# A change to a kernel

A Trainium2 kernel in raw Bass. Each change is traced through the code before it is run; then its result is given, and at the end why.

## The inputs

The reference program's inputs, by name, type and shape:

~~~text
x: float32 [6250, 128]
src: int32 [100000]
dst: int32 [100000]
edge_weight: float32 [100000]
L0_gnn_W_pre: float32 [128, 128]
L0_gnn_b_pre: float32 [128]
L0_gnn_W_conv: float32 [3, 128, 128]
L0_gnn_b_conv: float32 [3, 128]
L0_gnn_W_upd: float32 [3, 256, 128]
L0_gnn_b_upd: float32 [3, 128]
L1_gnn_W1: float32 [128, 128]
L1_gnn_b1: float32 [128]
L1_gnn_WA: float32 [128, 128]
L1_gnn_WB: float32 [4, 128]
L1_gnn_W2: float32 [128, 256]
L1_gnn_b2: float32 [128]
L2_gnn_W1: float32 [257, 128]
L2_gnn_b1: float32 [128]
L2_gnn_W2: float32 [128, 128]
L2_gnn_b2: float32 [128]
L2_gnn_U1: float32 [256, 128]
L2_gnn_c1: float32 [128]
L2_gnn_U2: float32 [128, 128]
L2_gnn_c2: float32 [128]
L3_gnn_W_msg: float32 [128, 128]
L3_gnn_b_msg: float32 [128]
L3_gnn_W_att: float32 [256, 1]
L3_gnn_b_att: float32 [1]
L3_gnn_W_ih: float32 [384, 128]
L3_gnn_b_ih: float32 [384]
L3_gnn_W_hh: float32 [384, 128]
L3_gnn_b_hh: float32 [384]
L3_gnn_gamma: float32 [128]
L3_gnn_beta: float32 [128]
~~~

## The kernel

This version passes the check below. Parts that the changes do not touch are left out, as marked.

~~~python
import concourse.bass as bass
from concourse import mybir
from contextlib import ExitStack
D = 128
N = 6250
E = 100000
P = 128
BLOCKS = -(-N // P)
NP_ = BLOCKS * P
TILES = -(-E // P)
GROUP = 4
RING = 16
SLOTS = -(-(TILES + BLOCKS - 1) // RING) * RING
SJ = -(-(SLOTS + GROUP) // P)
SPAD = SJ * P
# ... lines 16 to 23 stand in the diff
MIX = 4
BY_V = (0, 2)
LAG_O = 3
# ... lines 27 to 33 stand in the diff
CHUNK = 2048
CUTS = -(-E // CHUNK) - 1
STRIP = 8
KEYS = BLOCKS * STRIP
STRIPS = (NP_ + CUTS) // STRIP + 1
# ... lines 39 to 53 left out
L1, L2 = 0, 1
# ... lines 55 to 65 left out
ROWS = ["pre", "o1", "o2", "msg"]
# ... lines 67 to 85 left out
UNIT = {unit_: u for u, unit_ in enumerate(UNITS)}
def evacs(u):
    return EVAC[:u + 1].count(EVAC[u])
def gnn(nc, io, out):
    fp32, i32, bf16, fp16 = mybir.dt.float32, mybir.dt.int32, mybir.dt.bfloat16, mybir.dt.float16
    DVE = mybir.EngineType.DVE
    ALU, ACT = mybir.AluOpType, mybir.ActivationFunctionType
    ctx = ExitStack()
    with ctx:
        def sb(name, shape, dt=fp32):
            return ctx.enter_context(nc.sbuf_tensor(name, shape, dt))
        def sem(name):
            return ctx.enter_context(nc.semaphore(name))
# ... lines 99 to 102 left out
        tab1 = dram("tab_L1", [NP_, W_L1])
        tab2 = dram("tab_L2", [NP_, D])
# ... lines 105 to 107 left out
        rows_d = dram("rows_d", [2, SPAD, P], bf16)
        w_d = dram("w_d", [9, SPAD, P], bf16)
        c_d = dram("c_d", [3, D], bf16)
        pl = sb("planes", [P, 6, NP_])
        chunk = lambda p, c: pl[:, p, c * CH:(c + 1) * CH]
        block_of = lambda p, b: pl[:, p, b * P:(b + 1) * P]
        rg = sb("rg", [P, 2624])
        ring = rg[:, 0:RING * W_L1].rearrange("p (r w) -> p r w", w=W_L1)
        onehot = sb("onehot", [P, 2, GROUP, P])
# ... lines 117 to 122 stand in the diff
        real_row = sb("real_row", [P, ABUF, P], bf16)
        att = sb("att", [P, BLOCKS, SIDE])
        cbias = sb("cbias", [P, LAYERS])
        dlLT = sb("dlLT", [P, SPAD])
        blk = sb("blk", [1, SPAD], i32)
        cst = sb("cst", [P, 2 * P])
        slot_id = sb("slot_id", [P, SJ])
        matA = sb("matA", [P, len(MATS_A0), D])
# ... lines 131 to 139 left out
        stat = sb("stat", [P, 5, BLOCKS])
# ... lines 141 to 146 left out
        bsi = sb("bsi", [P, SJ], i32)
        ident, iota = cst[:, 0:P], cst[:, P:2 * P]
# ... lines 149 to 152 left out
        over_blocks = lambda name, k: brow[:, ROWS.index(name), :].rearrange("p (o d) -> p o d", o=1).broadcast_to([P, k, D])
        ps = ctx.enter_context(nc.psum_tensor("ps", [P, 8, 512], fp32))
        flat = ps[:, :, :].rearrange("p b n -> p (b n)")
        unit = lambda u, n=CH: flat[:, (u % 4) * 1024:(u % 4) * 1024 + n]
        ld_first, ld_cst, ld_x, ld_wA, ld_wB, ld_misc = (sem(f"ld_{n}") for n in ("first", "cst", "x", "wA", "wB", "misc"))
# ... lines 158 to 160 left out
        tab_written = sem("tab_written")
# ... lines 162 to 167 left out
        dve_setup = sem("dve_setup")
        node_done = sem("node_done")
        out_A, out_V = sem("out_A"), sem("out_V")
# ... lines 171 to 185 left out
        c_in = [sem(f"c_in{b}") for b in range(ABUF)]
        att_ready, prep_ready, adv_done = sem("att_ready"), sem("prep_ready"), sem("adv_done")
        gate_ready, weighted, pair_done = sem("gate_ready"), sem("weighted"), sem("pair_done")
        turn_in, turned = sem("turn_in"), sem("turned")
# ... lines 190 to 195 stand in the diff
        scaled_ready = sem("scaled_ready")
        scaled_by_v = sem("scaled_by_v")
        sig_ready = sem("sig_ready")
        rows_in = [sem(f"rows_in{q}") for q in range(QPL)]
# ... lines 200 to 217 left out
        out_sem = {"A": out_A, "V": out_V}
# ... lines 219 to 224 left out
        def await_unit(eng, name, c):
            eng.wait_ge(node_done, UNIT[name, c] + 1)
        rows_view = lambda p, w=D: pl[:, p, :].rearrange("p (b d) -> p b d", d=w)
        wide = lambda p, w: pl[:, p:p + 2, :].rearrange("p a n -> p (a n)")[:, 0:BLOCKS * w].rearrange("p (b d) -> p b d", d=w)
# ... lines 229 to 241 left out
        upper, ones = (pl[:, 4, 4 * SPAD + k * P:4 * SPAD + (k + 1) * P] for k in range(2))
        cw = scaled[0:1, 0, 0:2 * D].rearrange("p (c d) -> p c d", c=2)
        cpart = scaled[0:1, 1, 0:2 * D].bitcast(bf16).rearrange("p (c d) -> p c d", c=4)[:, 0:3, :]
        mean = scaled[:, 0, 0:BLOCKS * MIX].rearrange("p (b m) -> p b m", m=MIX)
        mrest = scaled[:, 1, 0:BLOCKS * MIX].rearrange("p (b m) -> p b m", m=MIX)
        mpart = scaled[:, 2, 0:BLOCKS * PARTS * MIX // 2].bitcast(bf16).rearrange("p (b k m) -> p b k m", k=PARTS, m=MIX)
# ... lines 248 to 254 stand in the diff
        hb_parts = [pl[:, 5, 0:half].bitcast(bf16), pl[:, 5, half:NP_].bitcast(bf16), pl[:, 3, 0:half].bitcast(bf16)]
        hb_rest = scaled[:, :, :].rearrange("p a n -> p (a n)")[:, 0:2 * CH].rearrange("p (t n) -> p t n", t=2)
        spare = pl[:, 1, 5 * SJ * P:]
        lead = BPAD + 1
# ... lines 259 to 312 left out
        selT = part(3, half, 0, 1).bitcast(bf16).rearrange("p (t n) -> p t n", t=2)
# ... lines 314 to 320 left out
        def used(p, s):
            return s + (CREDIT + p * SLOTS + 1)
        def added(p, s):
            return s + (CREDIT + p * (SLOTS + 1) + 2)
        def selected(p, q):
            return q + (p * (QUADS + 1) - (1 if p > L2 else 0) + 1)
        def steps_at(engine, at, n, top):
            return nc.values_load_multi_w_load_instructions(
                steps[0:1, bass.ds(at, n)], engines=[engine], min_val=0, max_val=top,
# ... lines 330 to 337 stand in the diff
            return q >= lag if isinstance(it, int) else True
        @block.sync
        def _(sp):
            sp.dma_start(fl[:, :, :], io["ends"]).then_inc(ld_first, 16)
            sp.dma_start(cst[:, :], io["cst"][:, 0:2 * P]).then_inc(ld_cst, 16)
            sp.dma_start(pl[:, 4, 4 * SPAD:4 * SPAD + 2 * P], io["cst"][:, 2 * P:4 * P]).then_inc(ld_cst, 16)
            sp.dma_start(slot_id[:, :], io["cst"][:, 4 * P:4 * P + SJ]).then_inc(ld_cst, 16)
            sp.dma_start(iota_s, io["cst"][:, 4 * P + SJ:4 * P + SJ + SPAD]).then_inc(ld_cst, 16)
            sp.dma_start(rows_view(5), io["x"].rearrange("(b p) d -> p b d", p=P)).then_inc(ld_x, 16)
            sp.dma_start(tiles_i[:, 0, :], io["es_ends"]).then_inc(ld_plan, 16)
            sp.dma_start(firsts_i[:, :], io["firsts"].rearrange("(o k) -> o k", o=1).broadcast_to([P, CUTS])).then_inc(ld_plan, 16)
            sp.dma_start(firsts[:, 0, :], io["first_no"].rearrange("(o k) -> o k", o=1).broadcast_to([P, CUTS])).then_inc(ld_plan, 16)
# ... lines 350 to 353 left out
            sp.dma_start(brow[:, :, :], io["brow"].rearrange("(o r) d -> o r d", o=1).broadcast_to([P, len(ROWS), D])).then_inc(ld_misc, 16)
# ... lines 355 to 358 left out
            sp.dma_start(blk_d[:].rearrange("(j q) -> q j", q=P), bsi[:, :], allow_slow_non_contiguous=True).then_inc(st_blk, 16)
            sp.wait_ge(st_blk, 16)
            sp.dma_start(blk[0:1, :], blk_d[:].rearrange("(o s) -> o s", o=1)).then_inc(ld_blk, 16)
            def table(stage, t, plane, w=D):
                both = pl[:, plane:plane + 2, :].rearrange("p a n -> p (a n)")
                for c in range(CHUNKS):
                    await_out(sp, stage, c)
                    sp.dma_start(dram_rows(t)[:, c * CB:(c + 1) * CB, :],
                                 both[:, c * CB * w:(c + 1) * CB * w].rearrange("p (b d) -> p b d", d=w)).then_inc(tab_written, 16)
            def load_rows(it, q):
                sp.wait_ge(run_ready, it * QPL + q + 1)
# ... lines 370 to 372 left out
                sp.dma_start(w9[0:9, q, :], w_d[:, bass.ds(s0, GROUP), :].rearrange("k g e -> k (g e)")).then_inc(rows_in[q], 16)
# ... lines 374 to 378 left out
            await_unit(sp, "t_keys", 4)
# ... lines 380 to 383 left out
            for s in range(BSLOTS):
# ... lines 385 to 388 left out
                sp.dma_start(A_d[:, bass.ds(rows[b], 1), :], strips[:, b:b + 1, :]).then_inc(strip_out[b], 16)
# ... lines 390 to 394 left out
            for n in range(LAYERS * VB):
# ... lines 396 to 401 left out
                sp.dma_start(real_row[:, n % ABUF, :], real_d[u:u + 1, :].broadcast_to([P, P])).then_inc(a_in[n % ABUF], 16)
                sp.dma_start(a_blk[n % ABUF][:, 0:VB_COLS[u]].rearrange("p (g r) k -> p g (r k)", r=STRIP), A_d[:, u * SPB:u * SPB + k, :]).then_inc(a_in[n % ABUF], 16)
            for c in range(CHUNKS):
                sp.wait_ge(elem, c + 1)
                sp.dma_start(dram_rows(x_keep)[:, c * CB:(c + 1) * CB, :], rows_view(2)[:, c * CB:(c + 1) * CB, :]).then_inc(x_moved, 16)
            table("t1", tab1, 3, W_L1)
            sp.wait_ge(x_moved, 16 * CHUNKS)
            for c in range(CHUNKS):
# ... lines 410 to 412 left out
                sp.dma_start(rows_view(1)[:, c * CB:(c + 1) * CB, :], dram_rows(x_keep)[:, c * CB:(c + 1) * CB, :]).then_inc(x_back, 16)
            sp.dma_start(matA[:, 0:len(MATS_A3), :], io["matsA3"]).then_inc(ld_wA, 16)
            table("t2", tab2, 4)
            sp.wait_ge(tab_written, 16 * CHUNKS * (L2 + 1))
# ... lines 417 to 420 left out
            await_unit(sp, "t3", CHUNKS - 1)
            sp.wait_ge(unlooped, LAYERS * VB)
            for q in range(PAIRS):
                for u in (2 * q, 2 * q + 1):
                    if q >= 2:
                        sp.wait_ge(prep_ready, q - 1)
                    sp.dma_start(real_row[:, u % ABUF, :], real_d[u:u + 1, :].broadcast_to([P, P])).then_inc(real_in[u % ABUF], 16)
# ... lines 428 to 432 left out
            for c in range(CHUNKS):
                await_out(sp, "o3", c)
                sp.dma_start(out.rearrange("(b p) d -> p b d", p=P)[:, c * CB:(c + 1) * CB, :], rows_view(1)[:, c * CB:(c + 1) * CB, :]).then_inc(done, 16)
            sp.wait_ge(done, 16 * CHUNKS)
        @block.gpsimd
        def _(pool):
            pool.wait_ge(dve_setup, 9)
            for j in range(SJ):
                pool.indirect_dma_start(got[:, j, :, :].rearrange("p c e -> p (c e)"), None, io["edges"].rearrange("t c e -> t (c e)"),
                                        bass.IndirectOffsetOnAxis(tsi[:, j:j + 1], 0)).then_inc(ld_slots, 16)
# ... lines 443 to 462 stand in the diff
                        pool.wait_ge(pooled, 3 * c + 2)
# ... lines 464 to 470 stand in the diff
        @block.vector
        def _(dve):
            chain = [0]
            def link(ins):
                chain[0] += 1
                ins.then_inc(dve_setup, 1)
                dve.wait_ge(dve_setup, chain[0])
            def statistics(n, xp, c):
# ... lines 479 to 488 left out
                dve.scalar_tensor_tensor(stat[:, 2, k], stat[:, 1, k], 0.25, stat[:, 2, k], ALU.mult, ALU.add).then_inc(sqrt_in, 1)
            def scales(n, c):
                k = slice(c * CB, (c + 1) * CB)
                dve.wait_ge(sqrt_out, CHUNKS * n + c + 1)
                link(dve.reciprocal(stat[:, 4, k], stat[:, 3, k]))
                dve.tensor_tensor(stat[:, 1, k], stat[:, 0, k], stat[:, 4, k], ALU.mult).then_inc(scales_ready, 1)
            def rows_out(stage, c, plane, bias=None):
                await_unit(dve, stage, c)
                src = unit(UNIT[stage, c]).rearrange("p (b d) -> p b d", d=D)
                dst = rows_view(plane)[:, c * CB:(c + 1) * CB, :]
                if bias is None:
# ... lines 500 to 516 stand in the diff
                dve.tensor_tensor(x, x, unit(UNIT[stage, c]).rearrange("p (b d) -> p b d", d=D), ALU.add).then_inc(out_V, 1)
            def add_and_count(n, stage, plane, c):
                add_chunk(stage, plane, c)
                dve.wait_ge(out_V, evacs(UNIT[stage, c]))
                statistics(n, plane, c)
            def bias_x(src, dst, bias, c):
                return dve.tensor_tensor(rows_view(dst)[:, c * CB:(c + 1) * CB, :], rows_view(src)[:, c * CB:(c + 1) * CB, :],
                                         over_blocks(bias, CB), ALU.add)
# ... lines 525 to 531 left out
            await_unit(dve, "off", 0)
            dve.tensor_copy(SM(2), unit(UNIT["off", 0], SJ)).then_inc(out_V, 1)
            dve.wait_ge(out_V, 1)
# ... lines 535 to 539 left out
            await_unit(dve, "slot", 0)
            dve.tensor_copy(small[:, 3:5, :].rearrange("p c j -> p j c"), unit(UNIT["slot", 0], 2 * SJ).rearrange("p (j c) -> p j c", c=2)).then_inc(out_V, 1)
            dve.wait_ge(out_V, 2)
            link(dve.tensor_scalar(SM(5), SM(3), 1.0, None, ALU.subtract))
            link(dve.tensor_copy(tsi[:, :], SM(5)))
            dve.wait_ge(ld_x, 16)
            for c in range(CHUNKS):
                statistics(0, 5, c)
            for c in range(CHUNKS):
                scales(0, c)
            dve.wait_ge(ld_slots, 32 * SJ)
            link(dve.tensor_copy(gotf, got))
# ... lines 552 to 558 stand in the diff
            link(dve.tensor_tensor(eq, dstf, dnextf, ALU.is_equal))
            link(dve.scalar_tensor_tensor(dlLr, eq, FAR, dlr, ALU.mult, ALU.add))
# ... lines 561 to 567 stand in the diff
            link(dve.tensor_copy(wpart[:, 0], got_w))
            link(dve.tensor_tensor(rest, got_w, wpart[:, 0], ALU.subtract))
            link(dve.tensor_copy(wpart[:, 1], rest))
            link(dve.tensor_tensor(rest, rest, wpart[:, 1], ALU.subtract))
            link(dve.tensor_copy(wpart[:, 2], rest))
            dve.wait_ge(ld_misc, 80)
            link(dve.tensor_copy(cpart[:, 0, :], cw[:, 0, :]))
            link(dve.tensor_tensor(cw[:, 1, :], cw[:, 0, :], cpart[:, 0, :], ALU.subtract))
            link(dve.tensor_copy(cpart[:, 1, :], cw[:, 1, :]))
            link(dve.tensor_tensor(cw[:, 1, :], cw[:, 1, :], cpart[:, 1, :], ALU.subtract))
            link(dve.tensor_copy(cpart[:, 2, :], cw[:, 1, :]))
            for s_, n_ in ((mm_done, CREDIT), (acc_done, CREDIT), (run_ready, QPL), (hid_out, QPL),
                           (msg_done, QPL), (msg_out, QPL), (runT_done, QPL), (runT_out, QPL), (maxed, QPL), (evacuated, BANKS)):
# ... lines 581 to 586 stand in the diff
                return dve.tensor_tensor(onehot[:, t % 2], a, b, ALU.is_equal)
            def add_group(p, it, s, bank, ready):
                first = blocks_at(DVE, it * RING + s)
# ... lines 590 to 596 stand in the diff
                planned_so_far[0] += 1
                ins.then_inc(planned, 1)
                dve.wait_ge(planned, planned_so_far[0])
            def over_edges(t):
                return t.rearrange("p (j o) -> p j o", o=1).broadcast_to([P, BJ, ES])
            await_unit(dve, "fold", 0)
            dve.tensor_copy(matA[:, 1:1 + LAYERS, :], unit(UNIT["fold", 0])[:, 0:LAYERS * D].rearrange("p (l d) -> p l d", d=D))
            dve.tensor_tensor(cbias[:, :], unit(UNIT["fold", 0])[:, LAYERS * D:LAYERS * D + LAYERS],
                              cols[:, COLS.index("u0"):COLS.index("u0") + LAYERS], ALU.add).then_inc(out_V, 1)
            dve.wait_ge(st_slots, 16 * 12)
            for c in range(CHUNKS + 1):
                if c < CHUNKS:
# ... lines 609 to 611 left out
                    dve.tensor_tensor(by_block(hb_rest[:, c % 2, :]), by_block(unit(UNIT["q0", c])), q_rows[0][:, c * CB:(c + 1) * CB, 0, :],
                                      ALU.subtract).then_inc(out_V, 1)
                if c >= 1:
                    cut = slice((c - 1) * CB, c * CB)
                    dve.wait_ge(q_mid, c)
                    dve.tensor_tensor(q_rows[0][:, cut, 2, :], by_block(hb_rest[:, (c - 1) % 2, :]), q_rows[0][:, cut, 1, :], ALU.subtract).then_inc(q_low, 1)
# ... lines 618 to 629 left out
            await_unit(dve, "when", 0)
            dve.tensor_copy(when[:, 0:2, :], unit(UNIT["when", 0], 2 * BJ).rearrange("p (n j) -> p n j", n=2)).then_inc(out_V, 1)
            dve.wait_ge(out_V, evacs(UNIT["when", 0]))
# ... lines 633 to 683 left out
            for s in range(BSLOTS):
                if s % HOTS == 0:
                    dve.wait_ge(counted, BANKS + max(s - HOTS, 0))
                    vals = src_val[:, :, s:s + HOTS].rearrange("p (o h) s -> p o h s", o=1).broadcast_to([P, P, 2, HOTS])
                    dve.tensor_tensor(src_hot[:, s // HOTS % 2].rearrange("p n (h s) -> p n h s", h=2), count_up.rearrange("p n (h s) -> p n h s", h=2),
                                      vals, ALU.is_equal).then_inc(src_ready, 1)
# ... lines 690 to 694 left out
            def unloop(n):
# ... lines 696 to 698 left out
                for j in range(2):
                    if 0 <= u - 1 + j < BLOCKS:
                        at = a_blk[b][:, 0:w, u - 1 + j]
# ... lines 702 to 705 left out
            def next_low(l, b):
                n = l * BLOCKS + b
                to = q_rows[(l + 1) % 2][:, b]
# ... lines 709 to 711 left out
                dve.tensor_tensor(next_left[:, b % 2, :], ps_next(b), to[:, 0, :], ALU.subtract).then_inc(next_rest, 1)
                dve.wait_ge(q_mid, CHUNKS + n + 1)
                dve.tensor_tensor(to[:, 2, :], next_left[:, b % 2, :], to[:, 1, :], ALU.subtract).then_inc(q_low, 1)
            for l in range(LAYERS):
                for u in range(VB + 2):
                    n, w = l * VB + u, VB_COLS[min(u, VB - 1)]
                    if u < VB:
# ... lines 719 to 734 left out
                        dve.tensor_tensor(agg_left[0:w, u % 2, :], agg_sum[0:w, u % 2, 0, :], agg_parts[0:w, u % 4, 0, :], ALU.subtract).then_inc(agg_rest, 1)
                        dve.wait_ge(agg_mid, n + 1)
                        dve.tensor_tensor(agg_parts[0:w, u % 4, 2, :], agg_left[0:w, u % 2, :], agg_parts[0:w, u % 4, 1, :], ALU.subtract).then_inc(agg_low, 1)
                    if l < LAYERS - 1 and u >= 3:
                        next_low(l, u - 3)
            for c in range(CHUNKS + 2):
# ... lines 741 to 743 left out
                    dve.wait_ge(ld_x2, 16)
                if c < CHUNKS:
                    add_and_count(1, "rows2", 5, c)
                if c >= 2:
# ... lines 748 to 796 stand in the diff
            link(dve.tensor_tensor(mrest, mrest, mpart[:, :, 1, :], ALU.subtract))
            dve.tensor_copy(mpart[:, :, 2, :], mrest).then_inc(means_ready, 1)
            for c in range(CHUNKS + LAG_O):
                if c < CHUNKS:
                    for m in range(MIX):
                        await_unit(dve, "mix", MIX * c + m)
                        dve.wait_ge(mixed, MIX * c + m + 1)
                        dve.tensor_tensor(chunk(m, c), chunk(m, c), unit(UNIT["mix", MIX * c + m]), ALU.mult).then_inc(out_V, 1)
                k = c - LAG_O
                if k >= 1:
                    dve.wait_ge(out_V, evacs(UNIT["o1", k - 1]))
# ... lines 808 to 811 left out
            dve.wait_ge(out_V, evacs(UNIT["o1", CHUNKS - 1]))
# ... lines 813 to 815 left out
            dve.memset(pl[:, 0, :], 0.0).then_inc(acc_done, 1)
            for c in range(CHUNKS):
                rows_out("t2", c, 4)
            for c in range(CHUNKS + 1):
                if c < CHUNKS:
# ... lines 821 to 824 left out
                    cut = slice(c * CH, (c + 1) * CH)
                    dve.tensor_tensor(hb_rest[:, c % 2, :], unit(u), hb_parts[0][:, cut], ALU.subtract).then_inc(out_V, 1)
                if c >= 1:
                    cut = slice((c - 1) * CH, c * CH)
                    dve.wait_ge(hb_mid, c)
                    dve.tensor_tensor(hb_parts[2][:, cut], hb_rest[:, (c - 1) % 2, :], hb_parts[1][:, cut], ALU.subtract).then_inc(hb_low, 1)
            def transposed_one_hots(it, q):
                dve.wait_ge(mm_done, used(L2, it * RING + q * GROUP - 2 * GROUP + GROUP - 1))
                dve.wait_ge(rows_in[q % QPL], (it + (q // QPL)) * 32 + 32)
                dve.tensor_scalar(selT[:, q % 2, :], rowbc[:, q % QPL, 0, :], slot_id[:, 0:1], None, ALU.is_equal).then_inc(st_ready, 1)
# ... lines 835 to 839 left out
            def max_step(it, q):
                at = LOOPS if isinstance(it, str) else it
# ... lines 842 to 850 left out
                if stages_of(it, q, 2):
                    one_hots(dlLT, q, at * RING + (q - 2) * GROUP).then_inc(sel_ready, 1)
                if stages_of(it, q, 3):
                    add_group(L2, at, (q - 3) * GROUP, 5 + (q - 3) % 2, lambda: dve.wait_ge(maxed, T + (QPL - 2)))
# ... lines 855 to 947 left out
        def _(act):
# ... lines 949 to 958 left out
            def normalise(n, c, xp, yp):
                act.wait_ge(scales_ready, CHUNKS * n + c + 1)
                for b in range(c * CB, (c + 1) * CB):
                    last = act.activation(rows_view(yp)[:, b, :], rows_view(xp)[:, b, :], ACT.Relu,
                                          scale=stat[:, 4, b:b + 1], bias=stat[:, 1, b:b + 1])
# ... lines 964 to 986 left out
            for c in range(CHUNKS + 1):
                if c < CHUNKS:
                    await_unit(act, "q0", c)
                    act.activation(q_rows[0][:, c * CB:(c + 1) * CB, 0, :], by_block(unit(UNIT["q0", c])), ACT.Copy).then_inc(q_top, 1)
                if c >= 1:
                    await_out(act, "q0", c - 1)
                    act.activation(q_rows[0][:, (c - 1) * CB:c * CB, 1, :], by_block(hb_rest[:, (c - 1) % 2, :]), ACT.Copy).then_inc(q_mid, 1)
            act.wait_ge(q_low, CHUNKS)
            act.wait_ge(ld_row, 16)
            for s in range(BSLOTS):
# ... lines 997 to 1001 left out
                act.activation(strips[:, b, :], flat[:, bass.ds(banks[b], KEYS)], ACT.Copy).then_inc(evacuated, 1)
            def next_top(l, b):
                n = l * BLOCKS + b
                to = q_rows[(l + 1) % 2][:, b]
                act.wait_ge(next_done, n + 1)
                act.activation(to[:, 0, :], ps_next(b), ACT.Copy).then_inc(q_top, 1)
                act.wait_ge(next_rest, n + 1)
                act.activation(to[:, 1, :], next_left[:, b % 2, :], ACT.Copy).then_inc(q_mid, 1)
            for l in range(LAYERS):
                for u in range(VB + 2):
                    n, w = l * VB + u, VB_COLS[min(u, VB - 1)]
                    if u < VB:
# ... lines 1014 to 1016 left out
                        act.activation(agg_parts[0:w, u % 4, 0, :], agg_sum[0:w, u % 2, 0, :], ACT.Copy).then_inc(agg_top, 1)
                        act.wait_ge(agg_rest, n + 1)
                        act.activation(agg_parts[0:w, u % 4, 1, :], agg_left[0:w, u % 2, :], ACT.Copy).then_inc(agg_mid, 1)
                    if 2 <= u < BLOCKS + 2:
                        act.wait_ge(new_done, l * BLOCKS + u - 1)
                        act.activation(block_of(2, u - 2), ps_new(u - 2), ACT.Relu, bias=cbias[:, l:l + 1]).then_inc(new_out, 1)
# ... lines 1023 to 1034 left out
                    out_chunk("H", c, chunk(5, c), ACT.Gelu, "g_b1")
                if c >= 1:
                    out_chunk("G", c - 1, chunk(1, c - 1), ACT.Gelu)
            act.wait_ge(elem, CHUNKS + 1)
            await_unit(act, "t1", CHUNKS - 1)
# ... lines 1040 to 1055 stand in the diff
                if c < CHUNKS:
                    for m in range(MIX):
                        act.activation(chunk(m, c), chunk(m, c), ACT.Gelu).then_inc(mixed, 1)
                    if c == 0:
                        for k in range(CHUNKS):
                            out_chunk("meanT", k, meanT[:, k * CH:(k + 1) * CH], ACT.Copy, rows=PARTS * MIX)
# ... lines 1062 to 1073 left out
            for c in range(CHUNKS + 1):
                if c < CHUNKS:
                    await_unit(act, "hb", c)
                    act.activation(hb_parts[0][:, c * CH:(c + 1) * CH], unit(UNIT["hb", c]), ACT.Copy).then_inc(hb_top, 1)
                if c >= 1:
                    await_out(act, "hb", c - 1)
                    act.activation(hb_parts[1][:, (c - 1) * CH:c * CH], hb_rest[:, (c - 1) % 2, :], ACT.Copy).then_inc(hb_mid, 1)
            def max_step(it, q):
                at = LOOPS if isinstance(it, str) else it
                T = at * QPL + q
                if not isinstance(it, str):
                    act.wait_ge(mm_done, used(L2, at * RING + q * GROUP + GROUP - 1))
                    act.wait_ge(msg_done, T + (QPL - 1))
                    act.activation(hidT[:, q % 2, :], ps[:, q % 2, :], ACT.Relu, bias=col("b1_")).then_inc(hid_out, 1)
                if stages_of(it, q, 1):
                    act.wait_ge(msg_done, T + QPL)
                    act.wait_ge(run_ready, T + (QPL - 1))
                    act.activation(msg, ps[:, 3, :], ACT.Identity, bias=col("b2")).then_inc(msg_out, 1)
                if stages_of(it, q, 2):
                    act.wait_ge(runT_done, T + (QPL - 1))
                    act.wait_ge(maxed, T + (QPL - 2))
                    act.activation(runT[:, :, :], ps[:, 4, :].rearrange("p (g n) -> p g n", g=GROUP), ACT.Copy).then_inc(runT_out, 1)
# ... lines 1096 to 1112 left out
            for q in range(PAIRS + 1):
                for k in range(TWOS if q < PAIRS else AT_AGG[1] + 1):
                    if q < PAIRS:
# ... lines 1116 to 1120 left out
                        for j in range(IN_TWO[k]):
                            last = act.activation(gate[:, t % 4, :, :, j], ps_adv(q).rearrange("p (i n) -> p i n", i=2), ACT.Sigmoid,
                                                  bias=att[:, 2 * k + j, 0:1])
# ... lines 1124 to 1137 left out
            for c in range(CHUNKS):
# ... lines 1139 to 1141 left out
                act.activation(chunk(3, c), chunk(3, c), ACT.Tanh, bias=col("in")).then_inc(gated, 1)
# ... lines 1143 to 1145 left out
            for c in range(CHUNKS):
                act.activation(chunk(3, c), chunk(4, c), ACT.Identity, scale=fin[:, 5:6], bias=fin[:, 7:8]).then_inc(gated, 1)
        @block.tensor
        def _(pe):
# ... lines 1150 to 1153 left out
            pe.matmul(unit(u, SJ), ones, SM(1), start=False, stop=True).then_inc(node_done, 1)
# ... lines 1155 to 1168 left out
            def transposed(stage, c, plane, ready):
                transposes(stage, c, plane, ready).then_inc(node_done, 1)
# ... lines 1171 to 1185 left out
            def product(stage, c, terms, ready):
                u = UNIT[stage, c]
                free_banks(pe, u)
                ready()
                for a, z in ((0, 512), (512, CH)):
                    for n, (mat, plane) in enumerate(terms):
                        last = pe.matmul(unit(u)[:, a:z], mat, chunk(plane, c)[:, a:z], start=(n == 0), stop=(n == len(terms) - 1))
                last.then_inc(node_done, 1)
# ... lines 1194 to 1208 stand in the diff
            for name, src, after in (("t_idx", srcf, 10), ("t_dl", dlr, 18), ("t_dlL", dlLr, 18)):
                pe.wait_ge(dve_setup, LN_STEPS + after)
                u = UNIT[name, 0]
                free_banks(pe, u)
                for j in range(SJ):
                    last = pe.transpose(unit(u, SPAD)[:, j * P:(j + 1) * P], src[:, j, :], ident)
# ... lines 1215 to 1240 left out
            pe.transpose(unit(u, P)[0:VB], vrel[:, :], ident).then_inc(node_done, 1)
# ... lines 1242 to 1251 left out
            pe.matmul(ps[:, BANKS - 1, 0:KEYS], no_weights, key_row, start=True, stop=True).then_inc(counted, BANKS)
# ... lines 1253 to 1305 left out
            for name, c in in_steps(L1_IN):
                if name == "H":
                    product(name, c, [(B("W1"), 4)], lambda: await_out(pe, "ln1", c))
                elif name == "G":
                    product(name, c, [(B("WA"), 5)], lambda: await_out(pe, "H", c))
                else:
                    transposes(name, c, 5, lambda: await_out(pe, "G", c))
# ... lines 1313 to 1330 stand in the diff
                u = UNIT["meanT", c]
                free_banks(pe, u)
                for b in range(CB):
                    last = pe.matmul(unit(u)[0:PARTS * MIX, b * P:(b + 1) * P], mpart[:, c * CB + b, :, :].rearrange("p k m -> p (k m)"),
# ... lines 1335 to 1357 left out
            pe.wait_ge(hb_low, CHUNKS)
            pe.wait_ge(ld_blk, 16)
            def max_step(it, q):
                at = LOOPS if isinstance(it, str) else it
# ... lines 1362 to 1368 stand in the diff
                        s = q * GROUP + g
                        to = ps[:, q % 2, g * P:(g + 1) * P]
# ... lines 1371 to 1377 stand in the diff
                    pe.wait_ge(hid_out, T + QPL)
                    pe.wait_ge(msg_out, T + (QPL - 1))
                    pe.matmul(ps[:, 3, :], B("W2"), hidT[:, (q - 1) % 2, :], start=True, stop=True).then_inc(msg_done, 1)
                if stages_of(it, q, 3):
                    pe.wait_ge(runT_out, T + (QPL - 2))
                    pe.wait_ge(sel_ready, selected(L2, T - 3))
                    pe.wait_ge(acc_done, added(L2, at * RING + (q - 5) * GROUP + GROUP - 1))
# ... lines 1385 to 1401 left out
            for name, c in in_steps(L2_OUT):
                if name == "u":
                    product(name, c, [(B("U1h"), 2), (B("U1a"), 0)], lambda: pe.wait_ge(acc_done, added(L2, SLOTS - 1)))
# ... lines 1405 to 1464 left out
def lay_out(inputs):
# ... lines 1466 to 1471 left out
    dst = np.concatenate([g["dst"], np.full(pad, NP_ - 1, i32)])
    src = np.concatenate([g["src"], np.zeros(pad, i32)])
    far = np.full(1, -1, i32)
# ... lines 1475 to 1525 left out
~~~

## The check

Each version is built for the chip and then run in the instruction-level simulator with its race detector on. The run must end, and the outputs must be finite and agree with the reference within bounds. A version can fail by a data race, a semaphore race, a deadlock, NaN or inf, wrong values, a read of memory that it has not written, or a refusal by the build. The simulator fills memory that was never written with NaN and refuses most reads of bytes that still belong to an earlier tile. The race detector takes semaphore waits and drains, with what follows from them, as order. Queue order serves between TensorE's matmuls and transposes, except in the row-tile case below; on another engine it does not order a compute instruction's write after an earlier compute instruction's read, whatever the distance. It also counts as data races, when nothing orders them, two engines on one PSUM bank and 32-partition quadrant, reads included; two matmuls from different row tiles of one tiling mode into one bank and quadrant; and two Pool instructions in which different Q7 cores both read or both write the same 16 partitions, the cores being counted from each operand's start partition. A wait on an engine's compute instruction covers its earlier compute instructions. Most reads of SBUF or PSUM bytes last written under another tensor's name are refused, padding included.

## Change 1, to the kernel above

~~~diff
--- before.py
+++ after.py
@@ -16,8 +16,12 @@
 TPAD = SJ * P
 QUADS = SLOTS // GROUP
 QPL = RING // GROUP
+MIX_RING = 2 * RING
+MIX_QPL = MIX_RING // GROUP
 CREDIT = RING + GROUP
 LOOPS = SLOTS // RING
+MIX_LOOPS = SLOTS // MIX_RING
+SUM_W = 16
 CB = 7
 CH = CB * P
 CHUNKS = BLOCKS // CB
@@ -27,7 +31,9 @@
 PARTS = 3
 LAYERS = 3
 LN_STEPS = 4 * CHUNKS
-W_L1 = D + 2 * MIX
+W_L1 = D + MIX + 8
+SIDES = 3 * MIX + 1
+SIDE_AT = 2 * (D + MIX)
 SIDE = 4
 ES = 256
 ES_TILES = -(-E // ES)
@@ -117,6 +123,7 @@
         scaled = sb("scaled", [P, 4, MIX * P])
         idxT = sb("idxT", [P, SPAD], i32)
         dlT = sb("dlT", [P, SPAD])
+        iota_b = sb("iota_b", [P, P], bf16)
         firsts = sb("firsts", [P, 2, CUTS])
         firsts_i = sb("firsts_i", [P, CUTS], i32)
         vrel = sb("vrel", [P, VB])
@@ -190,6 +197,7 @@
         split_step, split_done, folded, agg_out = sem("split_step"), sem("split_done"), sem("folded"), sem("agg_out")
         sqrt_in, sqrt_out = sem("sqrt_in"), sem("sqrt_out")
         gathered = [sem(f"gathered{q}") for q in range(QPL)]
+        mix_rows_in = [sem(f"mix_rows_in{q}") for q in range(MIX_QPL)]
         sel_ready = sem("sel_ready")
         mm_done = sem("mm_done")
         acc_done = sem("acc_done")
@@ -248,7 +256,13 @@
         ident_b = scaled[:, 3, 0:P // 2].bitcast(bf16)
         pick_b = scaled[0:PARTS * MIX, 3, P // 2:P // 2 + MIX * P // 2].bitcast(bf16).rearrange("p (m n) -> p m n", m=MIX)
         meanT = pl[0:PARTS * MIX, 4, 0:NP_ // 2].bitcast(bf16)
-        sums = pl[:, 4, :].rearrange("p (b n) -> p b n", n=P)
+        sums = pl[:, 4, 0:BLOCKS * SUM_W].rearrange("p (b n) -> p b n", n=SUM_W)
+        far = pl[:, 4, BLOCKS * SUM_W:BLOCKS * SUM_W + (MIX_RING - RING) * W_L1].rearrange("p (r w) -> p r w", w=W_L1)
+        mix_row = [ring[:, s, :] for s in range(RING)] + [far[:, s, :] for s in range(MIX_RING - RING)]
+        hot_b = onehot[:, :, :, :].rearrange("p a g n -> p (a g n)")[:, 0:GROUP * P].bitcast(bf16).rearrange("p (a g n) -> p a g n", a=2, g=GROUP)
+        dlT_b = dlT[:, 0:SPAD // 2].bitcast(bf16)
+        side_parts = pl[:, 3:5, :].rearrange("p a n -> p (a n)")[:, 0:BLOCKS * W_L1].bitcast(bf16).rearrange("p (b d) -> p b d", d=2 * W_L1)[:, :, SIDE_AT:]
+        side_rest = scaled[:, 1, 0:BLOCKS * MIX].rearrange("p (b m) -> p b m", m=MIX)
         SM = lambda i: small[:, i, :]
         srcf, dstf, dprevf, dnextf = (gotf[:, :, c, :] for c in range(4))
         half = NP_ // 2
@@ -330,8 +344,10 @@
                 skip_runtime_bounds_check_because="the set-up takes banks modulo their number, and rows from the strips and the dummies")[1]
         def blocks_at(engine, slot):
             return nc.values_load_multi_w_load_instructions(
-                blk[0:1, bass.ds(slot, GROUP)], engines=[engine], min_val=0, max_val=NP_ - P,
+                blk[0:1, bass.ds(slot, GROUP)], engines=[engine], min_val=0, max_val=BLOCKS - 1,
                 skip_runtime_bounds_check_because="the set-up clamps them")[1]
+        def block_at(plane, b):
+            return plane.rearrange("p (b n) -> p b n", n=P)[:, bass.ds(b, 1), :].rearrange("p o n -> p (o n)")
         def stages_of(it, q, lag):
             if isinstance(it, str):
                 return q < lag
@@ -443,20 +459,30 @@
             for j in range(SJ):
                 pool.indirect_dma_start(got_w[:, j, :], None, io["weights"],
                                         bass.IndirectOffsetOnAxis(tsi[:, j:j + 1], 0)).then_inc(ld_slots, 16)
-            def gather(p, table, width):
-                pool.wait_ge(tab_written, 16 * CHUNKS * (p + 1))
+            def gather_mix():
+                pool.wait_ge(tab_written, 16 * CHUNKS * (L1 + 1))
+                for t in range(QUADS):
+                    j = t % MIX_QPL
+                    if t >= MIX_QPL:
+                        pool.wait_ge(mm_done, used(L1, t * GROUP + GROUP - 1 - MIX_RING))
+                    for g in range(GROUP):
+                        at = t * GROUP + g
+                        pool.indirect_dma_start(mix_row[j * GROUP + g], None, tab1[:, :],
+                                                bass.IndirectOffsetOnAxis(idxT[:, at:at + 1], 0)).then_inc(mix_rows_in[j], 16)
+            def gather_max():
+                pool.wait_ge(tab_written, 16 * CHUNKS * (L2 + 1))
                 for t in range(QUADS):
                     q = t % QPL
-                    pool.wait_ge(mm_done, used(p, t * GROUP + GROUP - 1 - RING))
+                    pool.wait_ge(mm_done, used(L2, t * GROUP + GROUP - 1 - RING))
                     for g in range(GROUP):
                         at = t * GROUP + g
-                        pool.indirect_dma_start(ring[:, q * GROUP + g, 0:width], None, table[:, :],
+                        pool.indirect_dma_start(ring[:, q * GROUP + g, 0:D], None, tab2[:, :],
                                                 bass.IndirectOffsetOnAxis(idxT[:, at:at + 1], 0)).then_inc(gathered[q], 16)
             pool.wait_ge(planned, PLAN_TILES)
             for j in range(BJ):
                 pool.indirect_dma_start(got2[:, j, :, :].rearrange("p c e -> p (c e)"), None, io["pairs"],
                                         bass.IndirectOffsetOnAxis(when_i[:, 0, j:j + 1], 0)).then_inc(ld_pairs, 16)
-            gather(L1, tab1, W_L1)
+            gather_mix()
             for c in range(CHUNKS):
                 for n, (a, b, m) in enumerate(((0, 1, 1), (2, 3, 3), (0, 2, None))):
                     if m is None:
@@ -464,7 +490,7 @@
                     else:
                         await_out(pool, "mix", MIX * c + m)
                     pool.tensor_tensor(chunk(a, c), chunk(a, c), chunk(b, c), ALU.add).then_inc(pooled, 1)
-            gather(L2, tab2, D)
+            gather_max()
             for c in range(CHUNKS):
                 pool.wait_ge(gated, c + 1)
                 pool.tensor_tensor(chunk(4, c), chunk(2, c), chunk(3, c), ALU.subtract).then_inc(pooled, 1)
@@ -500,17 +526,17 @@
                     dve.tensor_copy(dst, src).then_inc(out_V, 1)
                 else:
                     dve.tensor_tensor(dst, src, over_blocks(bias, CB), ALU.add).then_inc(out_V, 1)
-            def wide_out(stage, c, plane, w, bias):
-                both = wide(plane, w)
-                await_unit(dve, stage, c)
-                src = unit(UNIT[stage, c], CH).rearrange("p (b d) -> p b d", d=D)
-                dst = both[:, c * CB:(c + 1) * CB, 0:D]
-                if bias is None:
-                    dve.tensor_copy(dst, src)
-                else:
-                    dve.tensor_tensor(dst, src, over_blocks(bias, CB), ALU.add)
-                dve.tensor_copy(both[:, c * CB:(c + 1) * CB, D:D + 4],
-                                unit(UNIT[stage, c], CH + 4 * CB)[:, CH:].rearrange("p (b d) -> p b d", d=4)).then_inc(out_V, 1)
+            def mix_table(c):
+                both = wide(3, W_L1)
+                k = slice(c * CB, (c + 1) * CB)
+                await_unit(dve, "t1", c)
+                dve.tensor_copy(both[:, k, 0:D], unit(UNIT["t1", c], CH).rearrange("p (b d) -> p b d", d=D))
+                mixers = unit(UNIT["t1", c], CH + MIX * CB)[:, CH:].rearrange("p (b m) -> p b m", m=MIX)
+                dve.tensor_copy(both[:, k, D:D + MIX], mixers)
+                link(dve.tensor_copy(side_parts[:, k, 0:MIX], mixers))
+                link(dve.tensor_tensor(side_rest[:, k, :], mixers, side_parts[:, k, 0:MIX], ALU.subtract))
+                link(dve.tensor_copy(side_parts[:, k, MIX:2 * MIX], side_rest[:, k, :]))
+                dve.tensor_tensor(side_parts[:, k, 2 * MIX:3 * MIX], side_rest[:, k, :], side_parts[:, k, MIX:2 * MIX], ALU.subtract).then_inc(out_V, 1)
             def add_chunk(stage, plane, c):
                 await_unit(dve, stage, c)
                 x = rows_view(plane)[:, c * CB:(c + 1) * CB, :]
@@ -552,7 +578,7 @@
             link(dve.tensor_scalar(bsi[:, :], got[:, :, 1, P - 1], 7, None, ALU.arith_shift_right))
             link(dve.tensor_tensor(SM(6), SM(4), bsi[:, :], ALU.subtract))
             link(dve.scalar_tensor_tensor(SM(7), slot_id[:, :], 1.0, SM(6), ALU.add, ALU.subtract))
-            link(dve.tensor_scalar(bsi[:, :], SM(7), float(BLOCKS - 1), float(P), ALU.min, ALU.mult))
+            link(dve.tensor_scalar(bsi[:, :], SM(7), float(BLOCKS - 1), None, ALU.min))
             link(dve.tensor_scalar(SM(8), SM(7), float(P), None, ALU.mult))
             first = small[:, 8:9, :].rearrange("p o j -> p j o").broadcast_to([P, SJ, P])
             link(dve.tensor_tensor(dlr, dstf, first, ALU.subtract))
@@ -561,7 +587,8 @@
             await_unit(dve, "t_idx", 0)
             dve.tensor_copy(idxT[:, :], unit(UNIT["t_idx", 0], SPAD)).then_inc(out_V, 1)
             await_unit(dve, "t_dl", 0)
-            dve.tensor_copy(dlT[:, :], unit(UNIT["t_dl", 0], SPAD)).then_inc(out_V, 1)
+            dve.tensor_copy(iota_b[:, :], iota)
+            dve.tensor_copy(dlT_b, unit(UNIT["t_dl", 0], SPAD)).then_inc(out_V, 1)
             link(dve.tensor_tensor(eq, dstf, dprevf, ALU.not_equal))
             link(dve.tensor_scalar(rr[:, :, 1, :], eq, LOW, None, ALU.mult))
             link(dve.tensor_copy(rr[:, :, 0, :], dlr))
@@ -581,6 +608,10 @@
                 dve.sem_inc(s_, n_)
             for s_ in strip_out:
                 dve.sem_inc(s_, 16)
+            def mix_hots(t, first_slot):
+                a = iota_b[:, :].rearrange("p (o n) -> p o n", o=1).broadcast_to([P, GROUP, P])
+                b = dlT_b[:, bass.ds(first_slot, GROUP)].rearrange("p (g o) -> p g o", o=1).broadcast_to([P, GROUP, P])
+                return dve.tensor_tensor(hot_b[:, t % 2], a, b, ALU.is_equal)
             def one_hots(dl, t, first_slot):
                 a = iota.rearrange("p (o n) -> p o n", o=1).broadcast_to([P, GROUP, P])
                 b = dl[:, bass.ds(first_slot, GROUP)].rearrange("p (g o) -> p g o", o=1).broadcast_to([P, GROUP, P])
@@ -590,7 +621,7 @@
                 ready()
                 for g in range(GROUP):
                     dve.wait_ge(acc_done, added(p, it * RING + (s + g - 1)))
-                    at = pl[:, 0, bass.ds(first[g], P)]
+                    at = block_at(pl[:, 0, :], first[g])
                     dve.tensor_tensor(at, at, ps[:, bank, g * P:(g + 1) * P], ALU.add).then_inc(acc_done, 1)
             planned_so_far = [0]
             def step(ins):
@@ -748,49 +779,51 @@
                     bias_x(5, 2, "o1", c - 2).then_inc(elem, 1)
             dve.memset(pl[:, 0, :], 0.0).then_inc(elem, 1)
             await_unit(dve, "t1", 0)
-            dve.memset(wide(3, W_L1)[:, :, D + MIX:W_L1], 1.0)
-            for c in range(CHUNKS):
-                wide_out("t1", c, 3, W_L1, None)
+            dve.memset(side_parts, 1.0)
+            for c in range(CHUNKS):
+                mix_table(c)
             dve.wait_ge(x_moved, 16 * CHUNKS)
             dve.memset(pl[:, 2, :], 0.0)
             await_out(dve, "t1", CHUNKS - 1)
-            one_hots(dlT, 0, 0).then_inc(sel_ready, 1)
+            mix_hots(0, 0).then_inc(sel_ready, 1)
             dve.wait_ge(tab_written, 16 * CHUNKS * (L1 + 1))
-            dve.memset(pl[:, 4, :], 0.0).then_inc(acc_done, 1)
+            dve.memset(sums, 0.0).then_inc(acc_done, 1)
             dve.wait_ge(zeroed, 2)
-            def scale_last(it, q, g):
+            def scale_last(it, j, g):
                 if g == 0:
-                    dve.wait_ge(gathered[q % QPL], (it + q // QPL) * (16 * GROUP) + 16 * GROUP * (L1 * LOOPS + 1))
-                    dve.wait_ge(sel_ready, selected(L1, it * QPL + q))
-                s = (q % QPL) * GROUP + g
-                dve.tensor_scalar(scaled[:, g, (MIX - 1) * P:MIX * P], onehot[:, q % 2, g, :], ring[:, s, D + MIX - 1:D + MIX], None,
+                    dve.wait_ge(mix_rows_in[j % MIX_QPL], (it + j // MIX_QPL) * (16 * GROUP) + 16 * GROUP)
+                    dve.wait_ge(sel_ready, selected(L1, it * MIX_QPL + j))
+                s = (j % MIX_QPL) * GROUP + g
+                dve.tensor_scalar(scaled[:, g, (MIX - 1) * P:MIX * P], hot_b[:, j % 2, g, :], mix_row[s][:, D + MIX - 1:D + MIX], None,
                                   ALU.mult).then_inc(scaled_by_v, 1)
-            def mix_step(it, q, more=True):
-                one_hots(dlT, q + 1, it * RING + (q + 1) * GROUP).then_inc(sel_ready, 1)
-                first = blocks_at(DVE, it * RING + q * GROUP)
+            def mix_step(it, j, more=True):
+                mix_hots(j + 1, it * MIX_RING + (j + 1) * GROUP).then_inc(sel_ready, 1)
+                first = blocks_at(DVE, it * MIX_RING + j * GROUP)
                 for g in range(GROUP):
-                    s = q * GROUP + g
-                    dve.wait_ge(mm_done, used(L1, it * RING + s))
-                    dve.wait_ge(acc_done, added(L1, it * RING + s - 1))
-                    at = pl[:, 4, bass.ds(first[g], MIX + 1)]
-                    dve.tensor_tensor(at, at, ps[:, 2 * (s % 4) + 1, 0:MIX + 1], ALU.add)
-                    at = pl[:, 0:MIX, bass.ds(first[g], P)]
-                    dve.tensor_tensor(at, at, ps[:, 2 * (s % 4), :].rearrange("p (m n) -> p m n", n=P), ALU.add).then_inc(acc_done, 1)
+                    s = j * GROUP + g
+                    dve.wait_ge(mm_done, used(L1, it * MIX_RING + s))
+                    dve.wait_ge(acc_done, added(L1, it * MIX_RING + s - 1))
+                    at = sums[:, bass.ds(first[g], 1), 0:SIDES]
+                    dve.tensor_tensor(at, at, ps[:, 2 * g + 1, 0:SIDES].rearrange("p (o n) -> p o n", o=1), ALU.add)
+                    at = pl[:, 0:MIX, :].rearrange("p m (b n) -> p m b n", n=P)[:, :, bass.ds(first[g], 1), :]
+                    dve.tensor_tensor(at, at, ps[:, 2 * g, :].rearrange("p (m o n) -> p m o n", o=1, n=P), ALU.add).then_inc(acc_done, 1)
                     if more and g in BY_V:
-                        scale_last(it, q + 1, g)
+                        scale_last(it, j + 1, g)
             for g in BY_V:
                 scale_last(0, 0, g)
-            with dve.Fori(0, LOOPS - 1) as i:
-                for q in range(QPL):
-                    mix_step(i, q)
-            for q in range(QPL):
-                mix_step(LOOPS - 1, q, more=q < QPL - 1)
+            with dve.Fori(0, MIX_LOOPS - 1) as i:
+                for j in range(MIX_QPL):
+                    mix_step(i, j)
+            for j in range(MIX_QPL):
+                mix_step(MIX_LOOPS - 1, j, more=j < MIX_QPL - 1)
             dve.wait_ge(acc_done, added(L1, SLOTS - 1))
             dve.tensor_copy(ident_b, ident)
             dve.tensor_copy(pick_b, pick[:, :, :])
-            link(dve.tensor_scalar(stat[:, 3, :], sums[:, :, MIX], 1.0, None, ALU.max))
+            dve.tensor_tensor(mrest, sums[:, :, MIX:2 * MIX], sums[:, :, 2 * MIX:3 * MIX], ALU.add)
+            link(dve.tensor_scalar(stat[:, 3, :], sums[:, :, 3 * MIX], 1.0, None, ALU.max))
+            link(dve.tensor_tensor(mrest, mrest, sums[:, :, 0:MIX], ALU.add))
             link(dve.reciprocal(stat[:, 4], stat[:, 3]))
-            link(dve.tensor_tensor(mean, sums[:, :, 0:MIX], stat[:, 4, :].rearrange("p (b o) -> p b o", o=1).broadcast_to([P, BLOCKS, MIX]), ALU.mult))
+            link(dve.tensor_tensor(mean, mrest, stat[:, 4, :].rearrange("p (b o) -> p b o", o=1).broadcast_to([P, BLOCKS, MIX]), ALU.mult))
             link(dve.tensor_copy(mpart[:, :, 0, :], mean))
             link(dve.tensor_tensor(mrest, mean, mpart[:, :, 0, :], ALU.subtract))
             link(dve.tensor_copy(mpart[:, :, 1, :], mrest))
@@ -1040,16 +1073,16 @@
             act.activation(pl[:, 1, :], pl[:, 0, :], ACT.Copy).then_inc(zeroed, 1)
             act.wait_ge(tab_written, 16 * CHUNKS * (L1 + 1))
             act.activation(pl[:, 3, :], pl[:, 0, :], ACT.Copy).then_inc(zeroed, 1)
-            with act.Fori(0, LOOPS) as i:
-                for q in range(QPL):
-                    act.wait_ge(gathered[q], i * (16 * GROUP) + 16 * GROUP * (L1 * LOOPS + 1))
-                    act.wait_ge(sel_ready, selected(L1, i * QPL + q))
+            with act.Fori(0, MIX_LOOPS) as i:
+                for j in range(MIX_QPL):
+                    act.wait_ge(mix_rows_in[j], i * (16 * GROUP) + 16 * GROUP)
+                    act.wait_ge(sel_ready, selected(L1, i * MIX_QPL + j))
                     for g in range(GROUP):
-                        s = q * GROUP + g
-                        act.wait_ge(mm_done, used(L1, i * RING + s - 4))
+                        s = j * GROUP + g
+                        act.wait_ge(mm_done, used(L1, i * MIX_RING + s - 4))
                         for m in range(MIX - 1 if g in BY_V else MIX):
-                            last = act.activation(scaled[:, s % 4, m * P:(m + 1) * P], onehot[:, q % 2, g, :], ACT.Copy,
-                                                  scale=ring[:, s, D + m:D + m + 1])
+                            last = act.activation(scaled[:, g, m * P:(m + 1) * P], hot_b[:, j % 2, g, :], ACT.Copy,
+                                                  scale=mix_row[s][:, D + m:D + m + 1])
                         last.then_inc(scaled_ready, 1)
             act.wait_ge(acc_done, added(L1, SLOTS - 1))
             for c in range(CHUNKS + 2):
@@ -1194,15 +1227,6 @@
             def settled(*stages):
                 for stage in stages:
                     await_out(pe, stage, CHUNKS - 1)
-            def sum_edges(p):
-                with pe.Fori(0, LOOPS) as i:
-                    for q in range(QPL):
-                        pe.wait_ge(gathered[q], i * (16 * GROUP) + 16 * GROUP * (p * LOOPS + 1))
-                        pe.wait_ge(sel_ready, selected(p, i * QPL + q))
-                        pe.wait_ge(acc_done, added(p, i * RING + (q - 2) * GROUP + GROUP - 1))
-                        for g in range(GROUP):
-                            last = pe.matmul(ps[:, q % 2, g * P:(g + 1) * P], ring[:, q * GROUP + g, 0:D], onehot[:, q % 2, g, :], start=True, stop=True)
-                        last.then_inc(mm_done, GROUP)
             pe.wait_ge(ld_wA, 16)
             for c in range(CHUNKS):
                 transposed("ln0", c, 0, lambda: pe.wait_ge(normed, c + 1))
@@ -1313,18 +1337,19 @@
                     four_more(UNIT[name, c], c, 1, side[:, 0, :]).then_inc(node_done, 1)
             settled("t1")
             pe.wait_ge(acc_done, added(L1, -1))
-            with pe.Fori(0, LOOPS) as i:
-                for q in range(QPL):
-                    pe.wait_ge(gathered[q], i * (16 * GROUP) + 16 * GROUP * (L1 * LOOPS + 1))
-                    pe.wait_ge(sel_ready, selected(L1, i * QPL + q))
+            with pe.Fori(0, MIX_LOOPS) as i:
+                for j in range(MIX_QPL):
+                    pe.wait_ge(mix_rows_in[j], i * (16 * GROUP) + 16 * GROUP)
+                    pe.wait_ge(sel_ready, selected(L1, i * MIX_QPL + j))
                     for g in range(GROUP):
-                        s = q * GROUP + g
-                        pe.wait_ge(scaled_ready, i * RING + s + 1)
+                        s = j * GROUP + g
+                        pe.wait_ge(scaled_ready, i * MIX_RING + s + 1)
                         if g in BY_V:
-                            pe.wait_ge(scaled_by_v, i * (QPL * len(BY_V)) + q * len(BY_V) + BY_V.index(g) + 1)
-                        pe.wait_ge(acc_done, added(L1, i * RING + s - 4))
-                        pe.matmul(ps[:, 2 * (s % 4) + 1, 0:MIX + 1], onehot[:, q % 2, g, :], ring[:, s, D:D + MIX + 1], start=True, stop=True)
-                        pe.matmul(ps[:, 2 * (s % 4), :], ring[:, s, 0:D], scaled[:, s % 4, :], start=True, stop=True).then_inc(mm_done, 1)
+                            pe.wait_ge(scaled_by_v, i * (MIX_QPL * len(BY_V)) + j * len(BY_V) + BY_V.index(g) + 1)
+                        pe.wait_ge(acc_done, added(L1, i * MIX_RING + s - 4))
+                        sides = mix_row[s][:, D + MIX:W_L1].bitcast(bf16)[:, 0:SIDES]
+                        pe.matmul(ps[:, 2 * g + 1, 0:SIDES], hot_b[:, j % 2, g, :], sides, start=True, stop=True)
+                        pe.matmul(ps[:, 2 * g, :], mix_row[s][:, 0:D], scaled[:, g, :], start=True, stop=True).then_inc(mm_done, 1)
             pe.wait_ge(acc_done, added(L1, SLOTS - 1))
             pe.wait_ge(means_ready, 1)
             for c in range(CHUNKS):
@@ -1362,7 +1387,7 @@
                 T = at * QPL + q
                 if not isinstance(it, str):
                     first = blocks_at(mybir.EngineType.PE, at * RING + q * GROUP)
-                    pe.wait_ge(gathered[q], at * (16 * GROUP) + 16 * GROUP * (L2 * LOOPS + 1))
+                    pe.wait_ge(gathered[q], at * (16 * GROUP) + 16 * GROUP)
                     pe.wait_ge(st_ready, T + 1)
                     pe.wait_ge(hid_out, T + (QPL - 1))
                     for g in range(GROUP):
@@ -1371,7 +1396,7 @@
                         cut = slice(g * P, (g + 1) * P)
                         pe.matmul(to, ring[:, s, 0:D], ident, start=True, stop=False)
                         for k in range(PARTS):
-                            pe.matmul(to, hb_parts[k][:, bass.ds(first[g], P)], selT[:, q % 2, cut], start=False, stop=False)
+                            pe.matmul(to, block_at(hb_parts[k], first[g]), selT[:, q % 2, cut], start=False, stop=False)
                         last = pe.matmul(to, c9[:, :], w9[0:9, q, cut], start=False, stop=True)
                     last.then_inc(mm_done, GROUP)
                 if stages_of(it, q, 1):
~~~

### Trace

1. The diff, hunk by hunk.
 - Constants: MIX_RING=32, MIX_QPL=8, MIX_LOOPS=832/32=26, SUM_W=16, W_L1=140, SIDES=13, SIDE_AT=264.
 - Tensors and semaphores: `iota_b` and eight `mix_rows_in`.
 - Views: `sums` shrinks to 784 floats of plane 4. `far`, `mix_row`, `hot_b`, `dlT_b`, `side_parts` and `side_rest` are new.
 - `blocks_at` now yields block numbers, and `block_at` slices by block.
 - Pool: `gather` splits into `gather_mix` and `gather_max`.
 - Vector: `mix_table` replaces `wide_out`; `bsi` loses its factor of P; `iota_b` and `dlT_b` are written; `mix_hots`, `add_group`, the memsets, the mix loop and the mean sums change.
 - Scalar: the mix loop runs 26 x 8 groups.
 - Tensor: `sum_edges` is removed, the mix loop changes, and the max step uses new gather counts and `block_at`.

2. Sizes. BLOCKS=49, NP_=6272, SLOTS=832, SPAD=896, QUADS=208. 832 is a multiple of 32, so 26 trips are exact. `ring` takes 16*140=2240 of the 2624 floats in `rg`. `far` is 784..3024 of plane 4. The table is 49*140=6860 floats, so its tail in plane 4 is 0..588, below `far`; the constants at 3584 lie above it. `hot_b` is 512 floats of the 1024 in `onehot`. Other aliases of `rg` are left out.

3. Do the first gathers into `far` overwrite something live? `pool.wait_ge(tab_written, 16 * CHUNKS * (L1 + 1))` follows every "t1" evacuation, hence the earlier PE reads of plane 4 for "H". The table tail is disjoint, and the shrunken `dve.memset(sums, 0.0)` no longer touches `far`. No conflict appears there.

4. Gather reuse. Group t=8 waits `used(L1, 3)`=24, which is the credit 20 plus slots 0..3. Group 207 waits used(L1, 799)=820, so slots 796..799 are finished, the last occupants of its rows 28..31. Vector and Scalar reads of those rows precede the matmul, through `scaled_by_v` and `scaled_ready`. Each semaphore gets 4*16=64 per trip, and the wait is i*64+64; the next increments depend on the matmul that follows those waits. The counts hold at trips 0, 13 and 25.

5. Loop counts. `sel_ready` is 1 at the start plus 208, or 209, which is QUADS+1 as `selected(L2, ...)` expects. `scaled_by_v` gets 2 per group, against i*16+j*2+index+1. The last lookahead reads `dlT_b` at 832..835, inside 896. `mm_done` ends at 852 and `acc_done` at 853, where the L2 formulas start.

6. Is `hot_b` rewritten too soon? `mix_hots(j + 1)` writes the half used by group j-1. The previous mix step already waited `used(L1, ...)` for all four slots of that group, and those matmuls waited for both scalers. The eight-group loop keeps the parity. The rewrite comes after every reader.

7. Operands. `hot_b` and `sides` are both bf16; the other matmul is fp32 by fp32. The sides end at column 13, inside bank 2g+1; the 512 products fill bank 2g. `at` has three free dimensions and one PSUM input, and the Trainium skill's scalar-operand page gives the two-tensor layout three 3-D patterns. "t1" reads 896+28=924 columns of 1024. Legal as far as printed lines show.

8. Block numbers. `bsi` is clipped to 48, and max_val=BLOCKS-1. Slicing the 49-block views of 128 columns by one block gives the old offset, the block number times 128. `SM(8)` still multiplies by P for the local destinations. `gathered` now starts at zero in L2, and its wait is at*64+64; `sum_edges` took only its own waits with it. Those agree.

9. New values. `iota_b` and the local numbers up to 127 are exact in bf16. The side columns are three parts of four mixers and a one; the mean adds high, middle and low and divides by column 12. `tensor_tensor(mrest, ...)` without a link is covered by the linked `stat` instruction after it, before `mrest` is read again.

10. `mix_table` for c=0, in issue order: `dve.memset(side_parts, 1.0)`, which has no increment and writes 16 bf16 columns of all 49 blocks. Then come `await_unit(dve, "t1", 0)`, the copy to 0:D, the copy to D:D+MIX, and `link(dve.tensor_copy(side_parts[:, k, 0:MIX], mixers))`. Does the last one write bytes of the memset? Yes: blocks 0..6, side columns 0..3, bytes 528..535 of each 560-byte row.

11. What orders these two writes? `link` waits after its own instruction, not before it. `await_unit` waits on `node_done`, which the PE raised for "t1" chunk 0 and which was already waited before the memset. The two intervening copies have no wait. No drain stands between. The first wait that covers the memset is the one after the overlapping copy. The old `wide_out` wrote D:D+4 against a memset of D+MIX:W_L1, which were disjoint, so the overlap is new.

12. Does Vector queue order serve? The check takes waits and drains as order and grants queue order to TensorE only. The Trainium skill's VectorE page describes the pipeline flush as a start-to-start gap, not a data-visibility fence. It measures stale reads, and does not say that two writes are safe. The second and third parts, and chunks 1..6, come after a link wait that covers the memset. Exactly one pair stays unordered, on every schedule.

13. The remaining places. `side_rest` is in `scaled[:, 1]`; Scalar's next writes there come after `sel_ready`, which follows the table. `meanT` overwrites `sums` and `far` only after `means_ready`. Neither raises a further fault.

14. Weighing. The counts, shapes and gather hazards close. The unordered pair of Vector writes, `memset(side_parts)` and the first part copy of chunk 0, is closed by no printed line. In-order writes would give the right values, so the expected report is a data race. The remaining doubt is whether the detector counts two writes of one engine's queue.

Verdict before the run: it fails with a data race (chance of passing: 35 in 100).

### Result

The version failed with a data race.

~~~text
RaceCondition: Single-core race (core 0)
WRITE(planes) without proper synchronization with prior op WRITE(planes) which is DVE instruction #4409, but this WRITE is only synchronized with DVE instructions through #4407.
Prior Instruction I-23751 : DVE Memset wait:S[node_done]>=54 out=[dt.bfloat16@planes_set+37896:[[75264, 128], [280, 49], [1, 16]]] mode=Const constant=16256 
Current Instruction I-23755 : DVE TensorCopy out=[dt.bfloat16@planes_set+37896:[[75264, 128], [280, 7], [1, 4]]] in=[dt.float32@ps_set+1920:[[4096, 128], [1, 28]]]  update:S[dve_setup]++1
Prior Instruction Traceback:
  File
~~~

## Trying a fix

Steps 10 to 12 found this: Memset I-23751 (DVE #4409) is `dve.memset(side_parts, 1.0)`; TensorCopy I-23755, synchronized only through #4407, is chunk 0's first-part copy. The message is cut at the traceback. Confining the memset to columns 12..15 makes them disjoint, as before, without another wait.

~~~diff
--- before.py
+++ after.py
@@ -780,5 +780,5 @@
             dve.memset(pl[:, 0, :], 0.0).then_inc(elem, 1)
             await_unit(dve, "t1", 0)
-            dve.memset(side_parts, 1.0)
+            dve.memset(side_parts[:, :, 3 * MIX:], 1.0)
             for c in range(CHUNKS):
                 mix_table(c)
~~~

The three parts fill columns 0..11 of `side_parts` and the memset now fills 12..15, so all 16 are written once and no Vector write overlaps another there. The table store still waits for `out_V`, which covers the earlier memset. No semaphore count or space total moves. The remaining risk is a fault in the gathers, the eight-group loop or left-out lines that the stop at chunk 0 hid; the printed counts close, so passing is likelier than not. Chance of passing: 77 in 100.

The patched version passed the check.

The run confirms that moving the fill off the part columns ends the reported race and that no later fault shows in the check; the patched version was not run on a chip. It cures the fault: the overlap is removed, with no wait added, and the bf16 parts, the ones column and the eight-group ring all stay. A wait that covers the memset before the first part copy would also have ordered the two writes. That the table store waits for `out_V` rests on the left-out body of `await_out`, so it is likely only.

## Why change 1 failed

The rule comes from the check: waits and drains give order, and queue order serves TensorE only, so two overlapping Vector writes need a wait or a drain that covers the first before the second. In the earlier kernel the memset of `D + MIX:W_L1` was disjoint from the copy to `D:D+4`, so no wait was needed.

Harm on a chip is not settled. The Trainium skill's VectorE page measures a stale read after a write, cured by one intervening op; two copies stand between the two writes here.

The trace in hindsight. Steps 10 to 12 decided it, and they hold. The recounts hold too: 784..3024 for `far`, used(L1, 799)=820, 209 for `sel_ready`, 852 and 853 at the end. The result closes step 14's doubt: the detector does count two writes of the Vector queue. Step 2 left other aliases of `rg` open, and step 7 rested on printed lines only; the patched version differs only in the memset, so the check found no fault there.

To carry over. When a fill that used to cover only columns that no later write touches is widened over a region whose parts are written next by the same queue, on an engine other than TensorE, check for a wait or a drain that covers the fill before the first overlapping write, or keep the two disjoint. A wait issued after that write comes too late.
